# A change to a kernel

A Trainium2 kernel in raw Bass. Each change is traced through the code before it is run; then its result is given, and at the end why.

## The inputs

From the reference program:

~~~python
kernel_name = 'mk_gnn_resnorm_d4_gnn_r32_61b624'
~~~

The reference program's inputs, by name, type and shape:

~~~text
x: float32 [3125, 64]
src: int32 [100000]
dst: int32 [100000]
edge_attr_64: float32 [100000, 64]
edge_type_8: int32 [100000]
L0_gnn_W_self: float32 [64, 64]
L0_gnn_b_self: float32 [64]
L0_gnn_W: float32 [8, 64, 64]
L0_gnn_att_src: float32 [8, 64]
L0_gnn_att_dst: float32 [8, 64]
L0_gnn_bias: float32 [8, 64]
L1_gnn_weight1: float32 [64, 64]
L1_gnn_weight2: float32 [64, 64]
L2_gnn_W_msg: float32 [3, 64, 64]
L2_gnn_W_self: float32 [3, 64, 64]
L2_gnn_b: float32 [3, 64]
L3_gnn_u: float32 [16, 32]
L3_gnn_W1: float32 [128, 128]
L3_gnn_b1: float32 [128]
L3_gnn_W2: float32 [128, 128]
L3_gnn_b2: float32 [128]
L3_gnn_Wa: float32 [128, 224]
L3_gnn_ba: float32 [128]
L3_gnn_Wb: float32 [64, 128]
L3_gnn_bb: float32 [64]
~~~

## The kernel

This version passes the check below. Parts that the changes do not touch are left out, as marked.

~~~python
from contextlib import ExitStack
import concourse.bass as bass
from concourse import mybir
from concourse.alu_op_type import AluOpType as ALU
ACT = mybir.ActivationFunctionType
AX = mybir.AxisListType.X
F32 = mybir.dt.float32
BF16 = mybir.dt.bfloat16
F16 = mybir.dt.float16
I32 = mybir.dt.int32
U32 = mybir.dt.uint32
P = 128
# ... lines 13 to 21 left out
EC = -(-E // P)
EP = EC * P
GN = P // R
NG = PAD_NODE // GN + 1
GW = 208
B = 8
NB0 = -(-((E + (NG - 1) * (P - 1)) // P + -(-(EP - E) // P)) // (2 * B)) * 2
NB3 = -(-(EC + NT + 1) // (2 * B)) * 2
NV = P * B
CR = (EP + P) // (20 * P) * P
MW = 7
RW = MW + D
# ... lines 34 to 39 left out
CW = 512
DC = -(-NP // CW)
RING = 6
AW = NT * GN
SW = AW + NT
# ... lines 45 to 47 left out
HELD = 4
# ... lines 49 to 54 left out
        self.eng, self.sem, self.n = eng, sem, 0
# ... lines 56 to 114 left out
def edge_keys(nc, k):
    with Stage(nc) as c:
        def sb(name, shape, dt=F32):
            return c.enter_context(nc.sbuf_tensor(name, shape, dt))
        def sem(name):
            return c.semaphore(name)
# ... lines 121 to 130 left out
        low = sb("low", [P, 98 * 8])
        high_hot = sb("high_hot", [P, 98 * 8, 16], BF16)
        low_hot = sb("low_hot", [P, 98 * 8, 16], BF16)
        rec = sb("rec", [P, EC, MW])
# ... lines 135 to 141 left out
        loaded, key_step, hot_ready, hist_ready = sem("loaded"), sem("key_step"), sem("hot_ready"), sem("hist_ready")
# ... lines 143 to 149 left out
        def _(sp):
# ... lines 151 to 155 left out
            sp.dma_start(k.meta[0:EP, :].rearrange("(p j) c -> p j c", p=P), rec[:]).then_inc(rec_written, 16)
# ... lines 157 to 176 left out
        def _(dve):
# ... lines 178 to 183 left out
            v.memset(high[:, EC:], -1.0).then_inc(key_step, 1)
            step.n += 1
            step(v.tensor_copy(high[:, 0:EC], tmp_i[:]))
            v.memset(low[:, EC:], -1.0).then_inc(key_step, 1)
            step.n += 1
            step(v.scalar_tensor_tensor(low[:, 0:EC], high[:, 0:EC], -16.0, low[:, 0:EC], ALU.mult, ALU.add))
            v.tensor_tensor(high_hot[:], high[:].unsqueeze(2).to_broadcast([P, 784, 16]),
                            k.iota_row[:, 0:16].unsqueeze(1).to_broadcast([P, 784, 16]),
                            ALU.is_equal).then_inc(hot_ready, 1)
            v.tensor_tensor(low_hot[:], low[:].unsqueeze(2).to_broadcast([P, 784, 16]),
                            k.iota_row[:, 0:16].unsqueeze(1).to_broadcast([P, 784, 16]),
                            ALU.is_equal).then_inc(hot_ready, 1)
            v.tensor_copy(src_f[:], src_i[:]).then_inc(key_step, 1)
            v.tensor_copy(dst_f[:], dst_i[:]).then_inc(key_step, 1)
            v.tensor_copy(next_f[:], next_i[:]).then_inc(key_step, 1)
            step.n += 3
            step(v.tensor_copy(type_f[:], type_i[:]))
            v.scalar_tensor_tensor(rec[:, :, 0].bitcast(U32), src_f[:], float(R), type_f[:], ALU.mult,
                                   ALU.add).then_inc(key_step, 1)
            v.scalar_tensor_tensor(rec[:, :, 1], dst_f[:], float(R), type_f[:], ALU.mult,
                                   ALU.add).then_inc(key_step, 1)
            v.tensor_copy(rec[:, :, 2], src_f[:]).then_inc(key_step, 1)
            v.tensor_copy(rec[:, :, 3], dst_f[:]).then_inc(key_step, 1)
            v.tensor_single_scalar(tmp_i[:], src_i[:], 7, ALU.arith_shift_right).then_inc(key_step, 1)
# ... lines 208 to 211 left out
            v.scalar_tensor_tensor(rec[:, :, 4], k.group_f[:], 2.0 * P, rec[:, :, 4], ALU.mult, ALU.add).then_inc(key_step, 1)
# ... lines 213 to 247 left out
def schedule(nc, k):
    with Stage(nc) as c:
        def sb(name, shape, dt=F32):
            return c.enter_context(nc.sbuf_tensor(name, shape, dt))
        def sem(name):
            return c.semaphore(name)
        cnt = sb("cnt", [P, GW])
        cnt3 = sb("cnt3", [P, GW // 8])
        up_i = sb("up_i", [P, GW], I32)
# ... lines 257 to 264 left out
        table_i = sb("table_i", [P, 4, B], I32)
        start_i = sb("start_own", [P, 4], I32)
# ... lines 267 to 270 left out
        loaded, step_sem, ready, written = sem("sched_loaded"), sem("sched_step"), sem("table_ready"), sem("table_written")
        block = c.enter_context(nc.Block())
        @block.sync
        def _(sp):
            sp.dma_start(cnt[:], k.count_row.partition_broadcast(P)).then_inc(loaded, 16)
            sp.wait_ge(ready, 1)
            for i in range(4):
                sp.dma_start(k.visit_i[i, :].rearrange("(p j) -> p j", p=P), table_i[:, i, :]).then_inc(written, 16)
            for i in range(2):
                sp.dma_start(k.visit_f[i, 1:1 + NV].rearrange("(p j) -> p j", p=P), group[:, i, :]).then_inc(written, 16)
            sp.dma_start(k.start_i, start_i[:]).then_inc(written, 16)
            sp.dma_start(k.visit_f[:, 0:1], k.minus_one[0:2, :]).then_inc(written, 16)
            sp.wait_ge(written, 16 * 8)
        @block.vector
        def _(dve):
# ... lines 286 to 290 left out
            step(v.memset(scrap[:], float(SLOTS - 1)))
# ... lines 292 to 296 left out
            for i, (counts, w) in enumerate(((cnt, GW), (cnt3, GW // 8))):
                step(v.tensor_scalar(visits[:, 0:w], counts[:], float(P - 1), None, ALU.add))
# ... lines 299 to 302 left out
                step(v.scalar_tensor_tensor(short[:, 0:w], visits[:, 0:w], -float(P), counts[:], ALU.mult, ALU.add))
# ... lines 304 to 311 left out
                step(v.scalar_tensor_tensor(off[:, i, :], k.visit_col[:], float(P), off[:, i, :], ALU.mult, ALU.add))
                step(v.tensor_scalar(off[:, i, :], off[:, i, :], float(EP), None, ALU.min))
                step(v.tensor_scalar(group[:, i, :], group[:, i, :], float(NG if i == 0 else NT), None, ALU.min))
                step(v.tensor_copy(table_i[:, 2 * i, :], off[:, i, :]))
                step(v.tensor_copy(table_i[:, 2 * i + 1, :], group[:, i, :]))
                if i == 0:
                    step(v.tensor_scalar(scrap[:], ends[:], 0.0, float(SLOTS), ALU.is_equal, ALU.mult))
# ... lines 319 to 328 left out
                    step(v.scalar_tensor_tensor(part[:], since[:], float(B), part[:], ALU.is_lt, ALU.mult))
                    step(v.tensor_scalar(over[:, 0:1], part[:], -1.0, float(B), ALU.mult, ALU.add))
                    step(v.scalar_tensor_tensor(part[:], since[:], 1.0, part[:], ALU.add, ALU.mult))
                    step(v.tensor_scalar(over[:, 1:2], part[:], -1.0, float(B), ALU.mult, ALU.add))
                    step(v.tensor_scalar(part[:], since[:], float(B), None, ALU.is_ge))
                    step(v.scalar_tensor_tensor(part[:], group[:, 0, 0:1], float(NG), part[:], ALU.is_lt, ALU.mult))
                    step(v.tensor_scalar(since[:], first, -float(SLOTS), None, ALU.add))
                    step(v.tensor_tensor(over[:, 2:3], since[:], part[:], ALU.mult))
                    step(v.tensor_scalar(over[:, 2:3], over[:, 2:3], float(SLOTS - 1), None, ALU.add))
                    step(v.scalar_tensor_tensor(over[:, 3:4], group[:, 0, 0:1], float(GN), part[:], ALU.mult, ALU.mult))
                    step(v.tensor_copy(start_i[:], over[:]))
            v.tensor_copy(scrap[:, 0:1], zeros[:, 0:1]).then_inc(ready, 1)
def node_tables(nc, k):
    with Stage(nc) as c:
        def sb(name, shape, dt=F32):
            return c.enter_context(nc.sbuf_tensor(name, shape, dt))
        def sem(name):
            return c.semaphore(name)
# ... lines 347 to 350 left out
        rows = sb("rows", [P, 2, R, TW])
        score = sb("score", [P, NT, 2, R])
        tab = sb("tab", [100, 2, 2, P])
# ... lines 354 to 360 stand in the diff
        none = sb("none", [P, SW], F16)
        dst_rest = sb("dst_rest", [P, NV])
        h_ps = c.enter_context(nc.psum_tensor("h_ps", [P, 2, CW], F32))
        s_ps = c.enter_context(nc.psum_tensor("s_ps", [P, 2, CW], F32))
        v_ps = c.enter_context(nc.psum_tensor("v_ps", [P, 4, CW], F32))
        loaded, watt_ps, watt_ready = sem("tables_loaded"), sem("watt_ps"), sem("watt_ready")
# ... lines 367 to 370 left out
        v_loaded, none_ready = sem("v_loaded"), sem("none_ready")
        block = c.enter_context(nc.Block())
        @block.sync
        def _(sp):
            for dst, src in ((w_cat[:], k.w_cat), (w_t[:], k.w_t), (att[:, 0:R], k.att_src), (att[:, R:2 * R], k.att_dst),
                             (k.x_t[:], k.x_cols), (k.x_n[:], k.x_rows.rearrange("(t p) d -> p t d", p=P))):
                sp.dma_start(dst, src).then_inc(loaded, 16)
# ... lines 378 to 386 stand in the diff
                sp.wait_ge(h_copied, t + 1)
                sp.wait_ge(s_copied, t + 1)
                sp.dma_start(k.table[t * P * R:(t + 1) * P * R, :].rearrange("(p r) f -> p (r f)", r=R),
# ... lines 390 to 430 left out
        def _(dve):
# ... lines 432 to 437 left out
            for t in range(NT):
                dve.wait_ge(h_ready, t + 1)
                if t >= 2:
                    dve.wait_ge(row_written[t % 2], 16 * (t // 2))
# ... lines 442 to 448 stand in the diff
            step(v.tensor_copy(k.heavy_i[:], over_any[:]))
            step(v.tensor_scalar(hundred[:, 0:1], k.iota_p[:], 0.0, None, ALU.add))
            step(v.tensor_scalar(hundred[:, 1:2], k.iota_p[:], 100.0, None, ALU.add))
            for a in range(2):
                step(v.tensor_scalar(visit_hot[:, a, :], group_b[0:100, :], hundred[0:100, a:a + 1], None, ALU.is_equal))
# ... lines 454 to 460 stand in the diff
            v.tensor_tensor(k.self_v[:], v_ps[:, 0:2, :].rearrange("p i c -> p (i c)"), k.dst_v[:],
                            ALU.add).then_inc(by_visit_copied, 1)
# ... lines 463 to 467 left out
def group_records(nc, k):
    with Stage(nc) as c:
        def sb(name, shape, dt=F32):
            return c.enter_context(nc.sbuf_tensor(f"gr_{name}", shape, dt))
        def sem(name):
            return c.semaphore(f"gr_{name}")
# ... lines 474 to 481 left out
        place_i = sb("place_i", [P, 1], U32)
        rec = sb("rec", [P, RW])
        before = c.enter_context(nc.psum_tensor("gr_before", [P, CW], F32))
        column = c.enter_context(nc.psum_tensor("gr_column", [P, CW], F32))
        copied, masks_ready, step_sem, hot_ready = sem("copied"), sem("masks_ready"), sem("step"), sem("hot_ready")
        counted, place_ready, loaded, placed = sem("counted"), sem("place_ready"), sem("loaded"), sem("placed")
        passed, skipped, tail_copied = sem("passed"), sem("skipped"), sem("tail_copied")
# ... lines 489 to 494 left out
        def _(sp):
            with sp.If(disorder(mybir.EngineType.SP) > 0):
# ... lines 497 to 502 left out
                sp.dma_start(rec[:, 0:MW], meta[:, 0:MW]).then_inc(loaded, 16)
                sp.dma_start(rec[:, MW:RW], features[:, 0:D]).then_inc(loaded, 16)
                with sp.Fori(1, EC) as j:
                    sp.wait_ge(placed, j * 32)
                    sp.dma_start(rec[:, 0:MW], meta[:, bass.ds(j * MW, MW)]).then_inc(loaded, 16)
                    sp.dma_start(rec[:, MW:RW], features[:, bass.ds(j * D, D)]).then_inc(loaded, 16)
            with sp.Else():
                sp.sem_inc(skipped, 1)
        @block.gpsimd
        def _(pool):
            with pool.If(disorder(mybir.EngineType.Pool) > 0):
# ... lines 514 to 517 left out
                with pool.Fori(0, EC) as j:
                    pool.wait_ge(loaded, j * 32 + 32)
                    pool.wait_ge(place_ready, j + 1)
                    pool.sem_inc(passed, 1)
                    pool.indirect_dma_start(k.attr, bass.IndirectOffsetOnAxis(place_i[:, 0:1], 0), rec[:, MW:RW], None
                                            ).then_inc(placed, 16)
                    pool.indirect_dma_start(k.meta, bass.IndirectOffsetOnAxis(place_i[:, 0:1], 0), rec[:, 0:MW], None
                                            ).then_inc(placed, 16)
                pool.wait_ge(placed, 32 * EC)
            with pool.Else():
                pool.sem_inc(skipped, 1)
        @block.tensor
        def _(pe):
# ... lines 531 to 536 left out
            with pe.Else():
                pe.sem_inc(skipped, 1)
        @block.vector
        def _(dve):
# ... lines 541 to 543 left out
            def body(j, first):
                ch.wait()
                v.tensor_tensor(hot[:], k.group_f[:, bass.ds(j, 1)].to_broadcast([P, GW]), iota_group[:],
                                ALU.is_equal).then_inc(hot_ready, 1)
# ... lines 548 to 562 left out
            with dve.Else():
                dve.sem_inc(skipped, 1)
class Chain:
    def __init__(self, eng, sem):
        self.eng, self.sem, self.base, self.n = eng, sem, 0, 0
# ... lines 568 to 574 left out
    def step(self, ins):
        self(ins)
        self.wait()
class Turn:
    def __init__(self, o, it=None):
        self.o, self.it = o, it
    def __call__(self, per, more=0):
        return self.o * per + more if self.it is None else self.it * (RING * per) + (self.o * per + more)
    def round(self, d):
        r = (self.o + d) // RING
        return r if self.it is None else self.it + r
    def pairs(self, d):
        r = (self.o + d) // 2
        return r if self.it is None else self.it * (RING // 2) + r
    def has(self, d):
        return self.it is not None or 0 <= self.o + d < NB0
    def after(self, d):
        return self.o >= d
def turns(eng, first, step):
    for o in range(first, RING):
        step(Turn(o))
    whole = NB0 // RING - 1
    with eng.Fori(0, whole) as it:
        for o in range(RING):
            step(Turn(RING + o, it))
    for o in range(RING * (whole + 1), NB0 + 2):
        step(Turn(o))
def attention(nc, k):
    with Stage(nc) as c:
        def sb(name, shape, dt=F32):
            return c.enter_context(nc.sbuf_tensor(f"at_{name}", shape, dt))
        def ps(name, shape, dt=F32):
            return c.enter_context(nc.psum_tensor(name, shape, dt))
        def sem(name):
            return c.semaphore(f"at_{name}")
# ... lines 610 to 619 stand in the diff
        hit_t = sb("hit_t", [P, 2, B, P], BF16)
        top = sb("top", [P, 2, B])
        run = sb("run", [P, 2, B + 1])
# ... lines 623 to 637 left out
        near = ps("near_ps", [P, 2, CW])
        rec_loaded = [sem(f"rec_loaded{s}") for s in range(RING)]
        gathered = [sem(f"gathered{s}") for s in range(RING)]
        best_step, fade_step, zed_step, key_step = sem("best_step"), sem("fade_step"), sem("zed_step"), sem("key_step")
# ... lines 642 to 647 left out
                                                             sem("weight_asked"))
        weight_ready, hw_ready, sums_ready, acc_step = (sem("weight_ready"), sem("hw_ready"), sem("sums_ready"),
# ... lines 650 to 656 stand in the diff
        block = c.enter_context(nc.Block())
        PARTS = NB0 // RING - 1
        @block.sync
        def _(sp):
            def load(n, d):
                s = (n.o + d) % RING
                _, offs = nc.values_load_multi_w_load_instructions(
                    k.att_row[0:1, 0, bass.ds(n(B, d * B), B)], engines=[mybir.EngineType.SP],
                    min_val=0, max_val=EP, skip_runtime_bounds_check_because="clamped to the table's end")
                if n.after(RING - d):
                    sp.wait_ge(gathered[s], n.round(d) * (16 * B))
                    sp.sem_inc(passed, 1)
                    sp.wait_ge(hot_ready, n(1, d + 1 - RING))
                for u in range(B):
                    sp.dma_start(rec[:, s, u, :], k.meta[bass.ds(offs[u], P), :]).then_inc(rec_loaded[s], 16)
            def records(it, rows):
# ... lines 673 to 675 left out
                sp.dma_start(k.attr[bass.ds(to + it * CR, rows), :].rearrange("(p r) f -> p (r f)", p=P),
                             k.edge_attr[bass.ds(it * CR, rows), :].rearrange("(p r) f -> p (r f)", p=P)
                             ).then_inc(rec_written, 16)
            def step(n):
                if n.has(4):
                    load(n, 4)
                if n.it is not None and n.o == RING:
                    records(n.it, CR)
            for o in range(4):
                load(Turn(o), 0)
            sp.dma_start(k.acc[:], k.table[0:(NG + 1) * P, :].rearrange("(g k) f -> k g f", k=P)).then_inc(acc_loaded, 16)
# ... lines 687 to 693 left out
            sp.wait_ge(sums_zeroed, 128 * NACC)
            for s in range(2):
# ... lines 696 to 715 stand in the diff
            a = nc.scalar
            def turned(n, d, h):
                s, half = (n.o + d) % 2, slice(4 * h, 4 * h + 4)
                act.wait_ge(masked_ready, n(2, 2 * d + h + 1))
                if h == 0 and n.after(2 - d):
# ... lines 721 to 723 left out
            def hits(n, h):
                s, half = n.o % 2, slice(4 * h, 4 * h + 4)
                if h == 0:
                    act.wait_ge(far_ready, n(1, 1))
                    if n.after(2):
# ... lines 729 to 731 left out
            def keep(n, d, i):
                if i == 0 and n.after(2 - d):
                    act.wait_ge(count_written[(n.o + d) % 2], n.pairs(d) * 16)
                act.wait_ge(near_ready, n(B, d * B + i + 1))
                a.copy(count[:, (n.o + d) % 2, i, 0:AW], near[:, (n.o + d) % 2, 0:AW]).then_inc(count_ready, 1)
            def store(n, d):
                act.wait_ge(count_ready, n(B, d * B + B))
                act.dma_start(k.slots[:, bass.ds(n(B, d * B), B), :], count[:, (n.o + d) % 2, 0:B]
                              ).then_inc(count_written[(n.o + d) % 2], 16)
            def step(n):
                if n.has(1):
                    keep(n, 1, 0)
                    keep(n, 1, 1)
                if n.has(-1):
                    act.wait_ge(weight_asked, n(1))
                    a.activation(weight[:, (n.o + 1) % 2], lz[:, (n.o + 1) % 2], ACT.Exp).then_inc(weight_ready, 1)
                if n.has(1):
                    keep(n, 1, 2)
                if n.has(0):
                    hits(n, 0)
                if n.has(1):
                    keep(n, 1, 3)
                if n.has(0):
                    act.wait_ge(fade_asked, n(1, 1))
                    a.activation(fade[:, n.o % 3], fade_in[:, n.o % 2], ACT.Exp).then_inc(fade_ready, 1)
                if n.has(1):
                    keep(n, 1, 4)
                if n.has(0):
                    hits(n, 1)
                if n.has(1):
                    keep(n, 1, 5)
                    turned(n, 1, 0)
                    keep(n, 1, 6)
                    turned(n, 1, 1)
                    keep(n, 1, 7)
                    store(n, 1)
            turns(act, -1, step)
        @block.tensor
        def _(pe):
            def scores(n, d, h):
                if h == 0:
                    pe.wait_ge(far_ready, n(1, d + 1))
                    if n.after(1 - d):
# ... lines 775 to 778 left out
            def picks(n, h):
                s = n.o % 2
                if h == 0:
                    pe.wait_ge(pick_ready, n(1, 1))
                    pe.wait_ge(hit_t_ready, n(2, 2))
                    if n.after(1):
# ... lines 785 to 789 left out
            def gather_sums(n, d, h):
                s = (n.o + d) % 2
                if h == 0:
                    pe.wait_ge(hw_ready, n(1, d + 1))
                    pe.wait_ge(hit_ready, n(2, 2 * d + 2))
                    if n.after(1 - d):
# ... lines 796 to 801 left out
            def carries(n, d):
                s, past = (n.o + d) % 2, (n.o + d + 1) % 2
                _, at = nc.values_load_multi_w_load_instructions(
                    k.start_row[0:1, bass.ds(n(1, d), 1), 0:2].rearrange("a p c -> a (p c)"),
                    engines=[mybir.EngineType.PE], min_val=0, max_val=B,
                    skip_runtime_bounds_check_because="a visit of a batch, or the zeros behind it")
                if n.after(1 - d):
                    pe.wait_ge(count_ready, n(B, d * B))
                    if n.after(2 - d):
                        pe.wait_ge(deg_added, n(1, d - 1))
                else:
                    pe.wait_ge(run_start, 5)
                for i in range(2):
                    pe.matmul(near[:, s, 0:SW], k.carry_by[:, i, :],
                              count[:, past, bass.ds(at[i], 1), :].rearrange("p i c -> p (i c)"), start=(i == 0), stop=False)
            def counts(n, d, i):
# ... lines 818 to 829 stand in the diff
                if n.has(1):
                    counts(n, 1, 1)
                if n.has(-2):
                    gather_sums(n, -2, 1)
                if n.has(1):
                    counts(n, 1, 2)
                    scores(n, 1, 0)
                    counts(n, 1, 3)
                    scores(n, 1, 1)
                    counts(n, 1, 4)
                if n.has(0):
                    picks(n, 0)
                if n.has(1):
                    counts(n, 1, 5)
                if n.has(0):
                    picks(n, 1)
                if n.has(1):
                    counts(n, 1, 6)
                    counts(n, 1, 7)
            turns(pe, -1, step)
        @block.vector
        def _(dve):
            v = nc.vector
            def pairs(n, d, u):
                return v.tensor_scalar(pair_hot[:, (n.o + d) % 2, u, 0:AW], k.iota_wide[:],
                                       rec[:, (n.o + d) % RING, u, 5:6], None, ALU.is_equal)
            def update(groups, n, d, u):
                a = k.acc[:, bass.ds(groups[u], 1), :].rearrange("p g f -> p (g f)")
                if n.after(1 - d) or u:
# ... lines 859 to 862 left out
            def step(n):
                here, back, next2, past = n.has(0), n.has(-1), n.has(2), n.has(-2)
                s, w = n.o % 2, (n.o + 1) % 2
                vis = bass.ds(n(B), B) if here else None
# ... lines 867 to 871 left out
                if n.has(1):
                    q = (n.o + 1) % RING
                    dve.wait_ge(gathered[q], (n.round(1) + 1) * (16 * B))
                    dve.wait_ge(key_step, n(3, 6))
                    if n.after(1):
                        dve.wait_ge(hit_ready, n(2))
                    v.scalar_tensor_tensor(far[:, w], miss[:, w].rearrange("p j u -> p u j"), -BIG, hs[:, q, :, D + 1:D + 2].to_broadcast([P, B, P]),
# ... lines 879 to 886 left out
                if back:
                    dve.wait_ge(zed_taken, n(1))
                    v.tensor_tensor(zed[:, w], hs[:, (n.o - 1) % RING, :, D + 1], drawn[:, w, :, 0], ALU.add).then_inc(zed_step, 1)
# ... lines 890 to 918 left out
                if next2:
                    m, q = n.o % 2, (n.o + 2) % RING
                    dve.wait_ge(rec_loaded[q], (n.round(2) + 1) * (16 * B))
                    if n.after(0):
# ... lines 923 to 929 stand in the diff
                    v.tensor_tensor(old[:, s], old[:, s], k.self_v[:, vis], ALU.max).then_inc(fade_step, 1)
                    dve.wait_ge(parts_step, n(4, 4))
# ... lines 932 to 936 left out
                if next2:
                    dve.wait_ge(key_step, n(3, 7))
                    v.tensor_tensor(miss[:, m], key[:, m].unsqueeze(1).to_broadcast([P, P, B]), k.iota_rep[:],
                                    ALU.not_equal).then_inc(key_step, 1)
                if here:
                    dve.wait_ge(fade_step, n(4, 4))
                    v.tensor_tensor(fade_in[:, s], lrelu_old[:, s], best[:, s], ALU.subtract).then_inc(fade_asked, 1)
# ... lines 944 to 952 stand in the diff
                if past:
                    groups = nc.values_load_multi_w_load_instructions(
                        k.att_row[0:1, 1, bass.ds(n(B, -2 * B), B)], engines=[mybir.EngineType.DVE],
# ... lines 956 to 958 left out
                for u in range(B):
# ... lines 960 to 965 left out
                    if back and u == 3:
                        dve.wait_ge(weight_ready, n(1))
                        v.tensor_tensor(hw[:, w], hs[:, (n.o - 1) % RING],
                                        weight[:, w].unsqueeze(2).to_broadcast([P, B, TW]), ALU.mult).then_inc(hw_ready, 1)
# ... lines 970 to 973 left out
            v.memset(count[:, :, 0:B, AW:SW], 0.0).then_inc(run_start, 1)
            v.tensor_copy(k.iota_rep[:], k.iota_row[:].unsqueeze(2).to_broadcast([P, P, B])).then_inc(run_start, 1)
# ... lines 976 to 981 left out
            dve.wait_ge(deg_added, NB0)
def finish_attention(nc, k):
    with Stage(nc) as c:
        def sb(name, shape, dt=F32):
            return c.enter_context(nc.sbuf_tensor(name, shape, dt))
        def sem(name):
            return c.semaphore(name)
# ... lines 989 to 997 left out
        loaded, fin_step, scaled, self_ready = sem("fin_loaded"), sem("fin_step"), sem("fin_scaled"), sem("self_ready")
# ... lines 999 to 1014 left out
        def _(dve):
# ... lines 1016 to 1019 left out
            for t in range(NT):
                a, b = t * per, min(t * per + per, groups)
                v.tensor_tensor(k.acc[:, a:b, 0:D], k.acc[:, a:b, 0:D],
                                inv[:, a:b].unsqueeze(2).to_broadcast([P, b - a, D]), ALU.mult).then_inc(scaled, 1)
# ... lines 1024 to 1032 left out
            step(v.tensor_tensor(k.pre[:], k.pre[:], bias_sum[:].unsqueeze(1).to_broadcast([P, NT, D]), ALU.add))
# ... lines 1034 to 1059 left out
        def sb(n, shape, dt=F32):
            return c.enter_context(nc.sbuf_tensor(f"{name}_{n}", shape, dt))
        def sem(n):
            return c.semaphore(f"{name}_{n}")
# ... lines 1064 to 1068 left out
        ln_step, var_ready, std_ready, normed, turned_ready, stored = (sem("step"), sem("var_ready"), sem("std_ready"),
                                                                       sem("normed"), sem("turned_ready"), sem("stored"))
# ... lines 1071 to 1137 left out
def neighbour_sum(nc, k, layer, order):
# ... lines 1139 to 1142 left out
    with Stage(nc) as c:
        def sb(n, shape, dt=F32):
            return c.enter_context(nc.sbuf_tensor(f"{name}_{n}", shape, dt))
        def sem(n):
            return c.semaphore(f"{name}_{n}")
# ... lines 1148 to 1161 left out
        step_sem, deg_asked, root_ready = sem("step"), sem("deg_asked"), sem("root_ready")
# ... lines 1163 to 1177 left out
        def _(sp):
# ... lines 1179 to 1183 left out
            def more(i, first):
# ... lines 1185 to 1189 left out
                sp.dma_start(extra[:].unsqueeze(1), k.slots[:, bass.ds(at, 1), 0:AW]).then_inc(extra_loaded, 16)
# ... lines 1191 to 1194 left out
            with sp.Else():
                sp.sem_inc(skipped, 1)
        @block.tensor
        def _(pe):
            def chunk_sums(i, q):
# ... lines 1200 to 1210 left out
                for t in range(NT):
                    if i == 0 and t % S == 0:
                        pe.wait_ge(v_ready, t // S + 1)
                    near = k.chunk[:, q % HELD, 1:1 + wide[1], t * GN:(t + 1) * GN]
# ... lines 1215 to 1235 left out
            def more(i, first):
# ... lines 1237 to 1240 left out
                for t in range(NT):
                    near = extra[:, t * GN:(t + 1) * GN]
# ... lines 1243 to 1253 left out
            with pe.Else():
                pe.sem_inc(skipped, 1)
# ... lines 1256 to 1281 left out
        def _(dve):
# ... lines 1283 to 1339 left out
            with dve.Else():
                dve.sem_inc(skipped, 1)
# ... lines 1342 to 1345 left out
def degree_layer(nc, k):
    with Stage(nc) as c:
        def sb(n, shape, dt=F32):
            return c.enter_context(nc.sbuf_tensor(f"deg_{n}", shape, dt))
        def sem(n):
            return c.semaphore(f"deg_{n}")
# ... lines 1352 to 1358 left out
        zeroed, loaded, turned_ready, inner_ready = sem("zeroed"), sem("loaded"), sem("turned"), sem("inner_ready")
# ... lines 1360 to 1397 left out
        def _(dve):
# ... lines 1399 to 1411 left out
            for b in range(4):
                t0, t1 = 7 * b, min(7 * b + 7, NT)
                part = turned[:, b, 0:(t1 - t0) * M].rearrange("p (t m) -> p t m", m=M)
                step(v.tensor_tensor(k.pre[:, t0:t1, :], part[:, :, 0:D],
                                     root[:, t0:t1].unsqueeze(2).to_broadcast([P, t1 - t0, D]), ALU.mult))
# ... lines 1417 to 1420 left out
        def sb(n, shape, dt=F32):
            return c.enter_context(nc.sbuf_tensor(f"lin{i}_{n}", shape, dt))
        def sem(n):
            return c.semaphore(f"lin{i}_{n}")
# ... lines 1425 to 1428 left out
        loaded, prod_ready, x_ready, turned_ready, x_copied = (sem("loaded"), sem("prod_ready"), sem("x_ready"),
                                                               sem("turned_ready"), sem("x_copied"))
# ... lines 1431 to 1472 left out
def edge_tables(nc, k):
    with Stage(nc) as c:
        def sb(n, shape, dt=F32):
            return c.enter_context(nc.sbuf_tensor(f"et_{n}", shape, dt))
        def sem(n):
            return c.semaphore(f"et_{n}")
        w1a = sb("w1a", [D, H])
        rest = sb("rest", [P, 2, 4, H])
        b2 = sb("b2", [3, H])
# ... lines 1482 to 1487 stand in the diff
        @block.sync
        def _(sp):
            sp.dma_start(w1a[:], k.w1a).then_inc(loaded, 16)
            sp.dma_start(b2[:], k.b2_rows).then_inc(loaded, 16)
# ... lines 1492 to 1500 stand in the diff
        @block.vector
        def _(dve):
# ... lines 1503 to 1505 left out
            for q in range(7):
# ... lines 1507 to 1509 left out
                src = y_ps[:, q, 0:w * H].rearrange("p (t h) -> p t h", h=H)
                step(v.tensor_copy(k.y[:, t0:t1, 0], src))
# ... lines 1512 to 1518 stand in the diff
            step(v.tensor_tensor(b2_part[:, 2], b2_rest[:], b2_part[:, 1], ALU.subtract))
            step(v.tensor_scalar(b2_sum[:], b2_part[:, 0], k.ident[0:3, 0:1], None, ALU.mult))
# ... lines 1521 to 1525 left out
def edge_loop(nc, k):
    with Stage(nc) as c:
        def sb(n, shape, dt=F32):
            return c.enter_context(nc.sbuf_tensor(f"el_{n}", shape, dt))
        def ps(n, shape, dt=F32):
            return c.enter_context(nc.psum_tensor(f"el_{n}", shape, dt))
        def sem(n):
            return c.semaphore(f"el_{n}")
        rec = sb("rec", [P, 2, B, D])
        pair = sb("pair", [P, 2, B, 2])
        ends = sb("ends", [P, 2, B, 2])
        near = sb("near", [P, 2, B])
        miss = sb("miss", [P, 2, B, P], BF16)
        hit_t = sb("hit_t", [P, 2, B, P], BF16)
        low = sb("low", [P, 2, B])
# ... lines 1541 to 1543 left out
        later = sb("later", [P, 2, B])
        place = sb("place", [P, 2, B])
        idx = sb("idx", [P, 4, 4], U32)
# ... lines 1547 to 1556 left out
        rec_loaded = [sem(f"rec_loaded{s}") for s in range(2)]
        added = [sem(f"added{a}") for a in range(NACC)]
        step_sem, ends_ready, miss_ready, miss_t_ready, hit_t_ready = (sem("step"), sem("ends_ready"), sem("miss_ready"),
                                                                       sem("miss_t_ready"), sem("hit_t_ready"))
        src_t_ready, join_ready, ea_ready, ea_copied = (sem("src_t_ready"), sem("join_ready"), sem("ea_ready"),
                                                        sem("ea_copied"))
        h1_ready, h1_done, h2_ready, h2_done, sum_ready, rows_ready, passed = (
            sem("h1_ready"), sem("h1_done"), sem("h2_ready"), sem("h2_done"), sem("sum_ready"), sem("rows_ready"),
            sem("passed"))
# ... lines 1566 to 1569 left out
        def _(sp):
            def body(it, first):
                for s in range(2):
                    _, offs = nc.values_load_multi_w_load_instructions(
                        k.visit_row[0:1, 0, bass.ds(it * (2 * B) + s * B, B)], engines=[mybir.EngineType.SP],
                        min_val=0, max_val=EP, skip_runtime_bounds_check_because="clamped to the table's end")
# ... lines 1576 to 1578 left out
                    for u in range(B):
                        sp.dma_start(rec[:, s, u, :], k.attr[bass.ds(offs[u], P), :]).then_inc(rec_loaded[s], 16)
                        sp.dma_start(pair[:, s, u, :], k.meta[bass.ds(offs[u], P), 2:4]).then_inc(rec_loaded[s], 16)
# ... lines 1582 to 1585 left out
        def _(pool):
            def body(it, first):
                for j in range(4):
                    pool.wait_ge(rows_ready, it * 4 + (j + 1))
                    pool.sem_inc(passed, 1)
                    for a in range(NACC):
                        if not (first and j == 0):
                            pool.wait_ge(added[a], it * 64 + 16 * j)
                            pool.sem_inc(passed, 1)
                        pool.indirect_dma_start(k.sums_flat[a], bass.IndirectOffsetOnAxis(idx[:, j, a:a + 1], 0),
# ... lines 1596 to 1602 left out
        def _(pe):
            def turn_ends(m, s, first):
# ... lines 1605 to 1613 left out
                for u in range(B):
                    t = pe.transpose(src_t[:, u, :], ends[:, s, u, 0:1].to_broadcast([P, P]), k.ident[:])
                t.then_inc(src_t_ready, 1)
            def turn_features(q, j, loads, first):
                s, h = (j // 2) % 2, j % 2
                if h == 0:
                    pe.wait_ge(rec_loaded[s], loads)
                if not first:
                    pe.wait_ge(ea_copied, q)
                pe.sem_inc(passed, 1)
                for u in range(4):
                    t = pe.transpose(ea_ps[0:D, u * P:(u + 1) * P], rec[:, s, 4 * h + u, :], k.ident[:])
                t.then_inc(ea_ready, 1)
            def tiles_of(m):
                return nc.values_load_multi_w_load_instructions(
                    k.visit_row[0:1, 1, bass.ds(m * B, B)], engines=[mybir.EngineType.PE],
# ... lines 1630 to 1744 left out
        def _(dve):
            v = nc.vector
            ch = Chain(dve, step_sem)
            def ends_of(m, s, loads, first):
                dve.wait_ge(rec_loaded[s], loads)
# ... lines 1750 to 1754 left out
                v.tensor_tensor(miss[:, s], near[:, s].unsqueeze(2).to_broadcast([P, B, P]),
                                k.iota_row[:].unsqueeze(1).to_broadcast([P, B, P]), ALU.not_equal).then_inc(miss_ready, 1)
# ... lines 1757 to 1804 left out
def node_update(nc, k):
    with Stage(nc) as c:
        def sb(n, shape, dt=F32):
            return c.enter_context(nc.sbuf_tensor(f"nu_{n}", shape, dt))
        def sem(n):
            return c.semaphore(f"nu_{n}")
# ... lines 1811 to 1817 left out
        ps = c.enter_context(nc.psum_tensor("nu_ps", [P, 7, CW], F32))
        ps_u = c.enter_context(nc.psum_tensor("nu_ps_u", [P, CW], F32))
        loaded, w_loaded, step_sem, mean_ready, turned, u_ready, ba_ready = (
            sem("loaded"), sem("w_loaded"), sem("step"), sem("mean_ready"), sem("turned"), sem("u_ready"), sem("ba_ready"))
# ... lines 1822 to 1862 left out
        def _(dve):
# ... lines 1864 to 1872 left out
            v.tensor_tensor(part[:, 0], part[:, 0], share[:].unsqueeze(2).to_broadcast([P, NT, H]),
# ... lines 1874 to 1885 left out
def gnn_stack_kernel(nc, x_rows, x_cols, src, dst, edge_type, edge_attr, w_cat, w_t, att_src, att_dst,
# ... lines 1887 to 1898 left out
    k.slots = dram("slots", [P, SLOTS, SW], F16)
# ... lines 1900 to 1903 left out
    k.visit_i = dram("visit_i", [4, NV], I32)
    k.start_i = dram("start_i", [P, 4], I32)
    k.visit_f = dram("visit_f", [2, NV + 1])
    k.table = dram("table", [NP * R, TW])
    k.score_row = dram("score_row", [2, NP * R])
    with ExitStack() as c:
        def sb(name, shape, dt=F32):
            return c.enter_context(nc.sbuf_tensor(name, shape, dt))
# ... lines 1912 to 1915 left out
        k.iota_rep = sb("iota_rep", [P, P, B], F16)
        k.iota_low = sb("iota_low", [P, P], F16)
        k.iota_wide = sb("iota_wide", [P, AW], F16)
        k.carry_by = sb("carry_by", [P, 2, P], F16)
# ... lines 1920 to 1929 left out
        k.unsorted_i = sb("unsorted_i", [1, 1], I32)
        k.aside_i = sb("aside_i", [1, 1], I32)
        k.zero_f = sb("zero_f", [P, 16])
        k.out_deg = sb("out_deg", [P, NT])
        k.final_row = sb("final_row", [1, GW + 8], I32)
        k.start_row = sb("start_row", [1, P, 4], I32)
        k.minus_past = sb("minus_past", [P, GW])
        k.heavy_i = sb("heavy_i", [1, 1], I32)
        k.x_n = sb("x_n", [P, NT, D])
# ... lines 1939 to 1946 stand in the diff
            k.zero = sb0("zero", [P, ZW])
            with ExitStack() as ck:
# ... lines 1949 to 1954 left out
            with ExitStack() as c1:
                def sb1(name, shape, dt=F32):
                    return c1.enter_context(nc.sbuf_tensor(name, shape, dt))
                k.self_v = sb1("self_v", [P, NV])
                k.dst_v = sb1("dst_v", [P, NV])
                k.dst_parts = sb1("dst_parts", [P, 3, NV], BF16)
                k.fresh = sb1("fresh", [P, NV])
                k.group_v = sb1("group_v", [P, NV])
                k.att_row = sb1("att_row", [1, 2, NV], I32)
# ... lines 1964 to 1967 left out
        with ExitStack() as c2:
# ... lines 1969 to 1973 left out
            k.chunk = sb2("chunk", [P, HELD, CG + 1, AW], F16)
# ... lines 1975 to 1987 left out
        with ExitStack() as c3:
            def sb3(name, shape, dt=F32):
                return c3.enter_context(nc.sbuf_tensor(name, shape, dt))
            k.y = sb3("y", [P, NT + 1, 3, H], BF16)
            k.w1b = sb3("w1b", [D, H])
            k.w2 = sb3("w2", [H, H])
# ... lines 1994 to 1999 stand in the diff
        layernorm(nc, k, "ln3", out=out)
def layout(i):
    import numpy as np
# ... lines 2003 to 2033 left out
~~~

## The check

Each version is built for the chip and then run in the instruction-level simulator with its race detector on. The run must end, and the outputs must be finite and agree with the reference within bounds. A version can fail by a data race, a semaphore race, a deadlock, NaN or inf, wrong values, a read of memory that it has not written, or a refusal by the build. The simulator fills memory that was never written with NaN and refuses most reads of bytes that still belong to an earlier tile.

## Change 1, to the kernel above

~~~diff
--- before.py
+++ after.py
@@ -354,7 +354,6 @@
         group_b = sb("group_b", [P, NV])
         prev_b = sb("prev_b", [P, NV])
         visit_hot = sb("visit_hot", [100, 2, NV])
-        tile_f = sb("tile_f", [P, NV])
         hundred = sb("hundred", [P, 2])
         over_row = sb("over_row", [1, P])
         over_any = sb("over_any", [1, 1])
@@ -378,9 +377,7 @@
             sp.wait_ge(none_ready, 1)
             sp.dma_start(group_b[:], k.visit_f[0, 1:1 + NV].partition_broadcast(P)).then_inc(v_loaded, 16)
             sp.dma_start(prev_b[:], k.visit_f[0, 0:NV].partition_broadcast(P)).then_inc(v_loaded, 16)
-            sp.dma_start(tile_f[:], k.visit_f[1, 1:1 + NV].partition_broadcast(P)).then_inc(v_loaded, 16)
             sp.dma_start(k.att_row[:], k.visit_i[0:2, :].rearrange("(a i) c -> a i c", a=1)).then_inc(v_loaded, 16)
-            sp.dma_start(k.visit_row[:], k.visit_i[2:4, :].rearrange("(a i) c -> a i c", a=1)).then_inc(v_loaded, 16)
             sp.dma_start(k.start_row[:], k.start_i.rearrange("(a p) c -> a p c", a=1)).then_inc(v_loaded, 16)
             sp.dma_start(k.slots[:, SLOTS - 1, :], none[:]).then_inc(v_loaded, 16)
             for t in range(NT):
@@ -442,7 +439,7 @@
                 v.tensor_copy(score[:, t], s_ps[:, t % 2, 0:2 * R].rearrange("p (w r) -> p w r", w=2)).then_inc(ones_ready, 1)
                 v.tensor_copy(rows[:, t % 2, :, D + 1:TW],
                               s_ps[:, t % 2, 0:R].unsqueeze(2)).then_inc(s_copied, 1)
-            dve.wait_ge(v_loaded, 16 * 7)
+            dve.wait_ge(v_loaded, 16 * 5)
             step(v.tensor_copy(over_row[:], k.start_row[:, :, 2]))
             step(v.tensor_scalar(over_row[:], over_row[:], float(SLOTS - 1), None, ALU.is_lt))
             step(v.tensor_reduce(over_any[:], over_row[:], AX, ALU.max))
@@ -454,7 +451,6 @@
             step(v.tensor_tensor(k.fresh[:], group_b[:], prev_b[:], ALU.not_equal))
             step(v.tensor_scalar(k.fresh[:], k.fresh[:], -BIG, None, ALU.mult))
             step(v.tensor_copy(k.group_v[:], group_b[:]))
-            step(v.tensor_scalar(k.tile_base[:], tile_f[:], float(P), None, ALU.mult))
             dve.wait_ge(by_visit_ready, 1)
             v.tensor_copy(k.dst_v[:], v_ps[:, 2:4, :].rearrange("p i c -> p (i c)")).then_inc(by_visit_copied, 1)
             dve.wait_ge(by_visit_copied, 1)
@@ -610,10 +606,10 @@
         rec = sb("rec_s", [P, RING, B, MW])
         hs = sb("hs", [P, RING, B, TW])
         key = sb("key", [P, 2, B], F16)
-        low = sb("low_at", [P, 2, B])
+        low = sb("low_at", [P, 3, B])
         miss = sb("miss", [P, 2, P, B], F16)
         far = sb("far", [P, 2, B, P])
-        low_hot = sb("src_low_hot", [P, 2, B, P], F16)
+        low_hot = sb("src_low_hot", [P, 3, B, P], F16)
         pair_hot = sb("pair_hot", [P, 2, B, SW], F16)
         count = sb("count_s", [P, 2, B + 1, SW], F16)
         hit = sb("hit", [P, 2, B, P])
@@ -650,7 +646,7 @@
                                                         sem("acc_step"))
         near_ready, count_ready, count_written = (sem("near_ready"), sem("count_ready"),
                                                   [sem("count_written0"), sem("count_written1")])
-        deg_added = sem("deg_added")
+        deg_added, low_ready = sem("deg_added"), sem("low_ready")
         iota_ready, run_start, passed = sem("iota_ready"), sem("run_start"), sem("passed")
         acc_loaded, sums_zeroed, rec_written = sem("acc_loaded"), sem("sums_zeroed"), sem("records_written")
         iota_high = sb("iota_high", [P, NT])
@@ -696,20 +692,38 @@
                 sp.wait_ge(count_written[s], 16 * (NB0 // 2))
         @block.gpsimd
         def _(pool):
+            def low_of(n, d, u):
+                m = nc.gpsimd.tensor_scalar(low_hot[:, (n.o + d) % 3, u, :], k.iota_low[:],
+                                            low[:, (n.o + d) % 3, u:u + 1], None, ALU.is_equal)
+                if u == B - 1:
+                    m.then_inc(low_ready, 1)
             def step(n):
-                if not n.has(0):
-                    return
                 s = n.o % RING
-                pool.wait_ge(rec_loaded[s], (n.round(0) + 1) * (16 * B))
-                if n.after(RING):
-                    pool.wait_ge(hw_ready, n(1, 1 - RING))
-                pool.sem_inc(passed, 1)
+                later = n.has(-2) and (n.it is not None or n.o >= 4)
+                if later:
+                    pool.wait_ge(key_step, n(3, -4))
+                    pool.sem_inc(passed, 1)
+                if n.has(0):
+                    pool.wait_ge(rec_loaded[s], (n.round(0) + 1) * (16 * B))
+                    if n.after(RING):
+                        pool.wait_ge(hw_ready, n(1, 1 - RING))
+                    pool.sem_inc(passed, 1)
+                if later and n.after(5):
+                    pool.wait_ge(near_ready, n(B, -4 * B))
+                    pool.sem_inc(passed, 1)
                 for u in range(B):
-                    pool.indirect_dma_start(hs[:, s, u, :], None, k.table,
-                                            bass.IndirectOffsetOnAxis(rec[:, s, u, 0:1].bitcast(U32), 0)
-                                            ).then_inc(gathered[s], 16)
+                    if n.has(0):
+                        pool.indirect_dma_start(hs[:, s, u, :], None, k.table,
+                                                bass.IndirectOffsetOnAxis(rec[:, s, u, 0:1].bitcast(U32), 0)
+                                                ).then_inc(gathered[s], 16)
+                    if later:
+                        low_of(n, -2, u)
             nc.gpsimd.iota(iota_high[:], [[1, NT]], base=0, channel_multiplier=0,
                            allow_small_or_imprecise_dtypes=True).then_inc(iota_ready, 1)
+            for o in range(2):
+                pool.wait_ge(key_step, 3 * o + 2)
+                for u in range(B):
+                    low_of(Turn(o), 0, u)
             turns(pool, 0, step)
         @block.scalar
         def _(act):
@@ -818,12 +832,13 @@
                 s = (n.o + d) % 2
                 if i:
                     pe.wait_ge(count_ready, n(B, d * B + i))
-                pe.matmul(near[:, s, 0:SW], low_hot[:, s, i, :], pair_hot[:, s, i, :], start=False,
+                pe.matmul(near[:, s, 0:SW], low_hot[:, (n.o + d) % 3, i, :], pair_hot[:, s, i, :], start=False,
                           stop=True, skip_group_check=(i > 0)).then_inc(near_ready, 1)
             def step(n):
                 if n.has(1):
                     carries(n, 1)
                     pe.wait_ge(hot_ready, n(1, 2))
+                    pe.wait_ge(low_ready, n(1, 2))
                     counts(n, 1, 0)
                 if n.has(-2):
                     gather_sums(n, -2, 0)
@@ -923,7 +938,7 @@
                         dve.wait_ge(near_ready, n(B, B))
                     v.scalar_tensor_tensor(key[:, m], k.group_v[:, bass.ds(n(B, 2 * B), B)], -float(P), rec[:, q, :, 1],
                                            ALU.mult, ALU.add).then_inc(key_step, 1)
-                    v.scalar_tensor_tensor(low[:, m], k.group_v[:, bass.ds(n(B, 2 * B), B)], -2.0 * P, rec[:, q, :, 4],
+                    v.scalar_tensor_tensor(low[:, (n.o + 2) % 3], k.group_v[:, bass.ds(n(B, 2 * B), B)], -2.0 * P, rec[:, q, :, 4],
                                            ALU.mult, ALU.add).then_inc(key_step, 1)
                 if here:
                     dve.wait_ge(fade_step, n(4, 2))
@@ -944,9 +959,6 @@
                 if next2:
                     v.tensor_tensor(pair_hot[:, m, :, AW:SW], rec[:, q, :, 6].unsqueeze(2).to_broadcast([P, B, NT]),
                                     iota_high[:].unsqueeze(1).to_broadcast([P, B, NT]), ALU.is_equal)
-                    dve.wait_ge(key_step, n(3, 8))
-                    v.tensor_tensor(low_hot[:, m], low[:, m].unsqueeze(2).to_broadcast([P, B, P]),
-                                    k.iota_low[:].unsqueeze(1).to_broadcast([P, B, P]), ALU.is_equal)
                 if here:
                     dve.wait_ge(count_ready, n(B, B))
                     v.tensor_tensor(k.out_deg[:], k.out_deg[:], near[:, s, AW:SW], ALU.add).then_inc(deg_added, 1)
@@ -1482,6 +1494,7 @@
         b2_part = sb("b2_part", [3, 3, H], BF16)
         b2_rest = sb("b2_rest", [3, H])
         b2_sum = sb("b2_sum", [3, H])
+        tile_f = sb("tile_f", [P, NV])
         y_ps = c.enter_context(nc.psum_tensor("y_ps", [P, 7, CW], F32))
         loaded, y_ready, step_sem = sem("loaded"), sem("y_ready"), sem("step")
         block = c.enter_context(nc.Block())
@@ -1492,9 +1505,11 @@
             sp.dma_start(k.w1b[:], k.w1b_in).then_inc(loaded, 16)
             sp.dma_start(k.w2[:], k.w2_in).then_inc(loaded, 16)
             sp.dma_start(k.b1[:], k.b1_in).then_inc(loaded, 16)
+            sp.dma_start(tile_f[:], k.visit_f[1, 1:1 + NV].partition_broadcast(P)).then_inc(loaded, 16)
+            sp.dma_start(k.visit_row[:], k.visit_i[2:4, :].rearrange("(a i) c -> a i c", a=1)).then_inc(loaded, 16)
         @block.tensor
         def _(pe):
-            pe.wait_ge(loaded, 80)
+            pe.wait_ge(loaded, 112)
             for t in range(NT):
                 pe.matmul(y_ps[:, t // 4, (t % 4) * H:(t % 4 + 1) * H], k.x_t[:, t * P:(t + 1) * P], w1a[:],
                           start=True, stop=True).then_inc(y_ready, 1)
@@ -1512,7 +1527,8 @@
                 step(v.tensor_tensor(rest[:, q % 2, 0:w], src, k.y[:, t0:t1, 0], ALU.subtract))
                 step(v.tensor_copy(k.y[:, t0:t1, 1], rest[:, q % 2, 0:w]))
                 step(v.tensor_tensor(k.y[:, t0:t1, 2], rest[:, q % 2, 0:w], k.y[:, t0:t1, 1], ALU.subtract))
-            dve.wait_ge(loaded, 80)
+            dve.wait_ge(loaded, 112)
+            step(v.tensor_scalar(k.tile_base[:], tile_f[:], float(P), None, ALU.mult))
             step(v.tensor_copy(b2_part[:, 0], b2[:]))
             step(v.tensor_tensor(b2_rest[:], b2[:], b2_part[:, 0], ALU.subtract))
             step(v.tensor_copy(b2_part[:, 1], b2_rest[:]))
@@ -1939,8 +1955,6 @@
         k.pre = sb("pre", [P, NT, D])
         k.eps = sb("eps", [P, 1])
         k.x_t = sb("x_t", [D, NP])
-        k.visit_row = sb("visit_row", [1, 2, NV], I32)
-        k.tile_base = sb("tile_base", [P, NV])
         with ExitStack() as c0:
             def sb0(name, shape, dt=F32):
                 return c0.enter_context(nc.sbuf_tensor(name, shape, dt))
@@ -1994,6 +2008,8 @@
             k.b1 = sb3("b1", [H, 1])
             k.b2_parts = sb3("b2_parts", [3, 4, H], BF16)
             k.ones_b = sb3("ones_b", [3, P], BF16)
+            k.visit_row = sb3("visit_row", [1, 2, NV], I32)
+            k.tile_base = sb3("tile_base", [P, NV])
             edge_tables(nc, k)
             edge_loop(nc, k)
         node_update(nc, k)
~~~

### Trace

1. The hunks, in the diff's order.
 - `node_tables` drops the SBUF buffer `tile_f`.
 - `node_tables` drops two loads, of `tile_f` and `k.visit_row`.
 - The `v_loaded` wait goes from 16 * 7 to 16 * 5.
 - The `k.tile_base` computation leaves `node_tables`.
 - In `attention`, `low` and `low_hot` go from 2 to 3 slots.
 - A semaphore `low_ready` is added.
 - The GpSimd body gains `low_of`, new waits on `key_step` and `near_ready`, a rearranged gather loop and a prologue for visits 0 and 1.
 - PE reads `low_hot[(n.o + d) % 3]` and waits on `low_ready`.
 - VectorE writes `low[(n.o + 2) % 3]`.
 - VectorE's own `low_hot` compare is removed, with its `key_step` wait.
 - `edge_tables` gains `tile_f`, two loads, waits of 112 and the `tile_base` step.
 - `k.visit_row` and `k.tile_base` move from the outer scope to `c3`.

2. `v_loaded` count. The remaining printed increments are group_b, prev_b, att_row, start_row and the `k.slots` row: five DMAs, 80 = 16 * 5. Before the change there were seven. The count agrees.

3. `edge_tables` count. Before: w1a, b2, w1b, w2, b1 make 5 * 16 = 80. Two more DMAs make 112, and both PE and VectorE wait for the full 112. `tile_f` is read after that wait. `k.visit_f` and `k.visit_i` were written in `schedule`, whose SP queue ends with `sp.wait_ge(written, 16 * 8)`. The sources therefore exist in DRAM.

4. Space. NV = 128 * 8 = 1024. `low_hot` grows by 8 * 128 * 2 = 2048 bytes and `low` by 32. The outer scope gives back 8192 for `visit_row` and 4096 for `tile_base` during attention, so that stage shrinks. In `c3` the two come back with the same bytes. `tile_f` adds 4096 bytes to `edge_tables` only, where a total cannot be formed. The printed readers of `visit_row` are in `edge_loop`, inside `c3`.

5. Legality of `nc.gpsimd.tensor_scalar(low_hot[...], k.iota_low[:], low[..., u:u + 1], None, ALU.is_equal)`. All operands are SBUF, so the Trainium skill's PSUM page is not offended: GpSimd touches no PSUM here. Shapes are [P, P] out, [P, P] in and a [P, 1] scalar. Each core works on its own partitions, and the scalar lies in the same partition, so no cross-core hazard appears.

6. Slot reuse of `low_hot`. Pool at turn n builds visit n-2 in slot (n-2) % 3. At n = 5 that is visit 3, slot 0, whose last reader is PE's visit 0. The wait is `near_ready >= n(B, -4 * B)` = 8 * 1 = 8, which is all of visit 0. At n = 20 the visit is 18, slot 0; the previous occupant is visit 15, and the wait is 8 * 16 = 128, through visit 15. At n = 4 visit 2 enters slot 2 for the first time. This closes.

7. Slot reuse of `low`. VectorE at turn n writes visit n+2, over visit n-1. It first waits `near_ready >= n(B, B)`, which is all of visit n's counts. PE issued those after `low_ready >= n + 1`, because its turn m handles visit m+1 after waiting `n(1, 2)` = m+2. Pool has therefore finished its compares of visit n-1. Does the increment on only the last compare of a visit cover the other seven? Each Q7 core takes its own share of successive instructions in turn, and completion requires all eight cores, so it does.

8. `key_step` values. Visit v raises it to 3v+1 (`key`), 3v+2 (`low`) and 3v+3 (`miss`), all from VectorE. Pool's steady wait `n(3, -4)` = 3(n-2)+2 names the `low` write of visit n-2. The prologue's `3 * o + 2` gives 2 for visit 0 and 5 for visit 1. The values themselves are right.

9. Can the prologue's value 5 arrive while Pool stands there? Pool's queue order is iota; wait `key_step >= 2`; eight compares; wait `key_step >= 5`; eight compares; then `turns(pool, 0, step)`, which holds every gather. No `gathered` increment can occur before `key_step` reaches 5.

10. VectorE by hand. The call that starts its turns is among the left-out lines. The code fixes enough, however: visit 0's block under `if n.has(1)` runs only at n.o = -1, and visit 1's `key` and `low` under `if next2` also belong to n.o = -1. Visit 0's belong to n.o = -2. At turn -2, `has(1)` tests 0 <= -1 and fails, `next2` holds, and VectorE loads no gathered data: `key_step` goes 1, 2, 3. Pool's first wait, for 2, is met.

11. Turn -1 on VectorE. `has(1)` tests 0 <= 0 and holds, with q = 0. The first wait in that block is `dve.wait_ge(gathered[q], (n.round(1) + 1) * (16 * B))`. `round(1)` = 0 // 6 = 0, so the threshold is 1 * 128. This block stands ahead of `if next2:` in `step`, so the `low` write of visit 1, which would make `key_step` 5, lies behind it on the same queue.

12. Is there another source for `gathered[0]`? The only printed increment is `.then_inc(gathered[s], 16)` on Pool's indirect DMA, eight per visit, making 128 for visit 0. Before the change Pool went straight to `turns` after iota, needing only `rec_loaded`. With the prologue, Pool waits for 5 with `key_step` at 3, and VectorE waits for 128 with `gathered[0]` at 0. SP's loads for visits 0 to 3 need neither and cannot break the pair.

13. Could an unseen increment lift `key_step` to 5 early? The waits `n(3, 6)` and `n(3, 7)` fix the tally at three per visit. At turn -1, `n(3, 6)` = 3 demands exactly visit 0's three, so a spare increment would spoil that wait. The cycle stands.

14. The remaining waits in the steady state look sound. Pool's turn n needs only `low` of visit n-2, which VectorE writes in turn n-4, long before it waits for the gather of visit n.

15. Weighing. Counts, slots, moved buffers and operand legality close on printed lines. The fault found is a cross-wait at the start of `attention`: Pool withholds the first gather until visit 1's `low` exists, and VectorE withholds that `low` until the first gather lands. It depends on no timing and occurs on every schedule. The forecast is a hang before any attention result is produced.

Verdict before the run: it deadlocks (chance of passing: 4 in 100).

### Result

The version deadlocked.

~~~text
DeadlockException: Deadlock detected!
simulate(): machine quiescent with 46 timeline(s) still parked — deadlock:
  core 0 I-1554: parked on SemWait { wait: SyncWait { sync_type: semaphore, id: 106, ant_name: Some("at_gathered0"), wait_mode: sem_ge_imm, wait_value: Some(128), wait_reg: None }, receive_overhead_ns: 0 }
  core 0 I-2278: parked on SemWait { wait: SyncWait { sync_type: semaphore, id: 115, ant_name: Some("at_key_step"), wait_mode: sem_ge_imm, wait_value: Some(5), wait_reg: None }, receive_overhead_ns: 35 }
  core 0 I-2862: parked on SemWait { wait: SyncWait { sync_type: semaphore, id: 133, ant_name: Some("at_near_ready"), wait_mode: sem_ge_imm, wait_value: Some(4), wait_reg: None }, receive_overhead_ns: 8 }
[cut]
~~~

## Trying a fix

Steps 9 to 12 found this: `at_gathered0` 128 is the value that VectorE waits for, and SP's `load` at turn 2 too, `at_key_step` 5 Pool's prologue; `at_near_ready` 4, ScalarE's `keep`, follows. The remaining message is cut. Visit 1's compares must follow visit 0's gathers; the steady `later` path, begun at turn 2, supplies that.

~~~diff
--- before.py
+++ after.py
@@ -700,5 +700,5 @@
             def step(n):
                 s = n.o % RING
-                later = n.has(-2) and (n.it is not None or n.o >= 4)
+                later = n.has(-2)
                 if later:
                     pool.wait_ge(key_step, n(3, -4))
@@ -721,8 +721,4 @@
             nc.gpsimd.iota(iota_high[:], [[1, NT]], base=0, channel_multiplier=0,
                            allow_small_or_imprecise_dtypes=True).then_inc(iota_ready, 1)
-            for o in range(2):
-                pool.wait_ge(key_step, 3 * o + 2)
-                for u in range(B):
-                    low_of(Turn(o), 0, u)
             turns(pool, 0, step)
         @block.scalar
~~~

Pool turns 0 and 1 now issue gathers first. Turn 2 waits for `key_step` 2 and builds visit 0; turn 3 waits for 5, which visit 0's gathers allow. `low_ready` still rises once per visit in order, and `near_ready` still guards reuse from turn 5. SP's first four loads need no Pool progress. Left-out waits in VectorE's turn -1, or an ordering lost with the removed `key_step` wait, could still hide a second fault, but passing is likely. Chance of passing: 83 in 100.

The patched version passed the check.

The pass confirms that the start-up cycle is gone and that no second fault showed behind it; the patched version was not run on a chip. It cures the fault: `low_hot` is still built on Pool. What it gives up is building visits 0 and 1 ahead of all gathers. The gathers of visits 2 and 3 stand behind the waits for `key_step` 2 and 5, the steady-state order; those of visits 0 and 1 stand behind neither. The two hunks were run together, so neither is proven alone.

## Why change 1 failed

The deciding rule is the code's own: two in-order queues deadlock when each stands at a wait whose increment lies behind the other's wait. Before the change VectorE compared its own `low` on its own queue, and Pool's first gathers needed just `rec_loaded`, so the cycle could not form. A chip would hang likewise (not run); the Trainium skill's hang page names unsatisfiable semaphore waits as a usual cause.

The trace in hindsight. The forecast was right. Steps 9 to 12 decided it, and the run bears them out. Step 14's "needs only" passes over the turn's other waits: `rec_loaded`, `near_ready` from n = 5 and `hw_ready` from n = 6. Recounting gives 80 and 112 for the loads, 8 and 128 for the `near_ready` waits, and three `key_step` increments per visit.

Step 10 relied on the left-out VectorE start call and reconstructed turns -2 and -1 from the waits; the parked waits fit that. Step 13's doubt about a hidden `key_step` increment is settled, since Pool is still parked at its second prologue wait. Step 4 left the `edge_tables` space total open; the build passed it, and the patched version passed the whole check.

To carry over. When work moves to another engine's queue with a prologue ahead of its main loop, list what that queue produces only after the prologue, and check that no producer of the prologue's awaited values waits for it first, directly or through another queue.
